# SBUF placement of the prologue staging buffers relative to the main-loop buffers in the attention and FFN block

A Trainium2 kernel in raw Bass, reviewed for correctness before it was run.

## The reference

~~~python
import numpy as np
import jax
import jax.numpy as jnp
def _softmax(x, axis=-1):
    return jax.nn.softmax(x, axis=axis)
def _gelu(x):
    return jax.nn.gelu(x, approximate=True)
def _silu(x):
    return jax.nn.silu(x)
def _sigmoid(x):
    return jax.nn.sigmoid(x)
def _layernorm(x, axis=-1, eps=1e-05):
    m = jnp.mean(x, axis=axis, keepdims=True)
    v = jnp.var(x, axis=axis, keepdims=True)
    return (x - m) / jnp.sqrt(v + eps)
def _scatter_add(tgt, idx, src, axis=0):
    return tgt.at[idx].add(src)
def _segment_sum(src, seg, n):
    return jax.ops.segment_sum(src, seg, n)
kernel_name = 'mk_prb_d1_jaxref_r8_7d2ec1'
def setup_inputs(seed: int=0):
    np.random.seed(seed)
    _w = jnp.asarray
    def _L0_attn_setup():
        import jax, jax.numpy as jnp
        import numpy as np
        B, T, C = (2, 256, 256)
        N_HEAD, N_KV, HEAD_DIM = (32, 8, 64)
        REPEATS = N_HEAD // N_KV
        WINDOW = 128
        ROPE_BASE = 10000.0
        def _rope(q, k):
            D = q.shape[-1]
            inv_freq = 1.0 / ROPE_BASE ** (jnp.arange(0, D, 2, dtype=jnp.float32) / D)
            ang = jnp.arange(q.shape[2], dtype=jnp.float32)[:, None] * inv_freq[None, :]
            cos = jnp.concatenate([jnp.cos(ang), jnp.cos(ang)], axis=-1)
            sin = jnp.concatenate([jnp.sin(ang), jnp.sin(ang)], axis=-1)
            def rot_half(x):
                x1, x2 = jnp.split(x, 2, axis=-1)
                return jnp.concatenate([-x2, x1], axis=-1)
            def apply(x):
                return x * cos + rot_half(x) * sin
            return (apply(q), apply(k))
        key = jax.random.key(seed)
        ks = jax.random.split(key, 5)
        s = 0.02
        return {'x': jax.random.normal(ks[0], (B, T, C), jnp.float32), 'Wq': jax.random.normal(ks[1], (C, N_HEAD * HEAD_DIM), jnp.float32) * s, 'Wk': jax.random.normal(ks[2], (C, N_KV * HEAD_DIM), jnp.float32) * s, 'Wv': jax.random.normal(ks[3], (C, N_KV * HEAD_DIM), jnp.float32) * s, 'Wo': jax.random.normal(ks[4], (N_HEAD * HEAD_DIM, C), jnp.float32) * s}
    _L0_attn_in = _L0_attn_setup()
    def _L0_ffn_setup():
        import jax, jax.numpy as jnp
        import numpy as np
        HIDDEN = 256
        INTER = 1024
        SCALE = 64.0
        def fwht(x):
            orig_shape = x.shape
            n = orig_shape[-1]
            x = x.reshape(-1, n)
            h = 1
            while h < n:
                x = x.reshape(-1, n // (2 * h), 2, h)
                a, b = (x[:, :, 0, :], x[:, :, 1, :])
                x = jnp.stack([a + b, a - b], axis=2).reshape(-1, n)
                h *= 2
            return (x / jnp.sqrt(jnp.asarray(n, x.dtype))).reshape(orig_shape)
        key = jax.random.key(seed)
        ks = jax.random.split(key, 8)
        inp = jax.random.normal(ks[0], (4, 256, HIDDEN), dtype=jnp.float32)
        SU_ug = jnp.where(jax.random.bernoulli(ks[1], 0.5, (HIDDEN,)), 1.0, -1.0).astype(jnp.float32)
        SU_dp = jnp.where(jax.random.bernoulli(ks[2], 0.5, (INTER,)), 1.0, -1.0).astype(jnp.float32)
        Wscale_ug = jax.random.uniform(ks[3], (2 * INTER,), jnp.float32, 0.5, 1.5)
        Wscale_dp = jax.random.uniform(ks[4], (HIDDEN,), jnp.float32, 0.5, 1.5)
        W_up = jax.random.normal(ks[5], (INTER, HIDDEN), dtype=jnp.float32) * 0.02
        W_gate = jax.random.normal(ks[6], (INTER, HIDDEN), dtype=jnp.float32) * 0.02
        W_down = jax.random.normal(ks[7], (HIDDEN, INTER), dtype=jnp.float32) * 0.02
        return {'input': inp, 'SU_ug': SU_ug, 'SU_dp': SU_dp, 'Wscale_ug': Wscale_ug, 'Wscale_dp': Wscale_dp, 'W_up': W_up, 'W_gate': W_gate, 'W_down': W_down}
    _L0_ffn_in = _L0_ffn_setup()
    _d = {'L0_attn_x': _L0_attn_in['x'], 'L0_attn_Wq': _L0_attn_in['Wq'], 'L0_attn_Wk': _L0_attn_in['Wk'], 'L0_attn_Wv': _L0_attn_in['Wv'], 'L0_attn_Wo': _L0_attn_in['Wo'], 'L0_ffn_SU_ug': _L0_ffn_in['SU_ug'], 'L0_ffn_SU_dp': _L0_ffn_in['SU_dp'], 'L0_ffn_Wscale_ug': _L0_ffn_in['Wscale_ug'], 'L0_ffn_Wscale_dp': _L0_ffn_in['Wscale_dp'], 'L0_ffn_W_up': _L0_ffn_in['W_up'], 'L0_ffn_W_gate': _L0_ffn_in['W_gate'], 'L0_ffn_W_down': _L0_ffn_in['W_down']}
    _x0 = _d['L0_attn_x']
    _d['L0_attn_x'] = jax.random.normal(jax.random.fold_in(jax.random.key(seed), 1), (8, 512, 256), dtype=_x0.dtype)
    del _x0
    return _d
def reference(L0_attn_x, L0_attn_Wq, L0_attn_Wk, L0_attn_Wv, L0_attn_Wo, L0_ffn_SU_ug, L0_ffn_SU_dp, L0_ffn_Wscale_ug, L0_ffn_Wscale_dp, L0_ffn_W_up, L0_ffn_W_gate, L0_ffn_W_down):
    def _L0_attn_ref(x, Wq, Wk, Wv, Wo):
        import jax, jax.numpy as jnp
        import numpy as np
        B, T, C = (2, 256, 256)
        N_HEAD, N_KV, HEAD_DIM = (32, 8, 64)
        REPEATS = N_HEAD // N_KV
        WINDOW = 128
        ROPE_BASE = 10000.0
        def _rope(q, k):
            D = q.shape[-1]
            inv_freq = 1.0 / ROPE_BASE ** (jnp.arange(0, D, 2, dtype=jnp.float32) / D)
            ang = jnp.arange(q.shape[2], dtype=jnp.float32)[:, None] * inv_freq[None, :]
            cos = jnp.concatenate([jnp.cos(ang), jnp.cos(ang)], axis=-1)
            sin = jnp.concatenate([jnp.sin(ang), jnp.sin(ang)], axis=-1)
            def rot_half(x):
                x1, x2 = jnp.split(x, 2, axis=-1)
                return jnp.concatenate([-x2, x1], axis=-1)
            def apply(x):
                return x * cos + rot_half(x) * sin
            return (apply(q), apply(k))
        Bx, Tx, Cx = x.shape
        q = (x @ Wq).reshape(Bx, Tx, N_HEAD, HEAD_DIM).transpose(0, 2, 1, 3)
        k = (x @ Wk).reshape(Bx, Tx, N_KV, HEAD_DIM).transpose(0, 2, 1, 3)
        v = (x @ Wv).reshape(Bx, Tx, N_KV, HEAD_DIM).transpose(0, 2, 1, 3)
        q, k = _rope(q, k)
        qg = q.reshape(Bx, N_KV, REPEATS, Tx, HEAD_DIM)
        scale = 1.0 / jnp.sqrt(jnp.float32(HEAD_DIM))
        scores = jnp.einsum('bgrtd,bgsd->bgrts', qg, k) * scale
        i = jnp.arange(Tx)[:, None]
        j = jnp.arange(Tx)[None, :]
        allowed = (j <= i) & (i - j < WINDOW)
        scores = jnp.where(allowed, scores, -jnp.inf)
        attn = jax.nn.softmax(scores.astype(jnp.float32), axis=-1).astype(q.dtype)
        out = jnp.einsum('bgrts,bgsd->bgrtd', attn, v)
        out = out.reshape(Bx, N_HEAD, Tx, HEAD_DIM).transpose(0, 2, 1, 3).reshape(Bx, Tx, N_HEAD * HEAD_DIM)
        return out @ Wo
    def _L0_ffn_ref(input, SU_ug, SU_dp, Wscale_ug, Wscale_dp, W_up, W_gate, W_down):
        import jax, jax.numpy as jnp
        import numpy as np
        HIDDEN = 256
        INTER = 1024
        SCALE = 64.0
        def fwht(x):
            orig_shape = x.shape
            n = orig_shape[-1]
            x = x.reshape(-1, n)
            h = 1
            while h < n:
                x = x.reshape(-1, n // (2 * h), 2, h)
                a, b = (x[:, :, 0, :], x[:, :, 1, :])
                x = jnp.stack([a + b, a - b], axis=2).reshape(-1, n)
                h *= 2
            return (x / jnp.sqrt(jnp.asarray(n, x.dtype))).reshape(orig_shape)
        n = SU_ug.shape[0]
        x = input.reshape(-1, n)
        x = fwht(x * SU_ug) / SCALE
        x_up = x @ W_up.T * (Wscale_ug[:INTER] * SCALE)
        x_gate = x @ W_gate.T * (Wscale_ug[INTER:] * SCALE)
        x = jax.nn.silu(x_gate) * x_up
        x = fwht(x * SU_dp) / SCALE
        x = x @ W_down.T * (Wscale_dp * SCALE)
        return x.reshape(input.shape)
    x = L0_attn_x
    xn = _layernorm(x, axis=-1)
    x = x + _L0_attn_ref(xn, L0_attn_Wq, L0_attn_Wk, L0_attn_Wv, L0_attn_Wo) + _L0_ffn_ref(xn, L0_ffn_SU_ug, L0_ffn_SU_dp, L0_ffn_Wscale_ug, L0_ffn_Wscale_dp, L0_ffn_W_up, L0_ffn_W_gate, L0_ffn_W_down)
    return x
_drawn_inputs = setup_inputs
def setup_inputs(seed=0):
    import zlib
    import numpy as np
    out = dict(_drawn_inputs(seed))
    spreads = {}
    factors = {'L0_attn_Wq': 8.0, 'L0_attn_Wk': 8.0, 'L0_ffn_Wscale_ug': 3.958, 'L0_ffn_Wscale_dp': 5.499}
    for name, (base, spread) in spreads.items():
        noise = np.random.default_rng([zlib.crc32(name.encode()), seed]).standard_normal(out[name].shape)
        drawn = base * np.exp(spread * noise) if base else spread * noise
        out[name] = jnp.asarray(drawn.astype(out[name].dtype))
    for name, factor in factors.items():
        out[name] = (out[name] * factor).astype(out[name].dtype)
    return out
~~~

## The kernel before

This version failed with a data race:

~~~text
RaceCondition: Single-core race (core 0)
WRITE(p_cur) without proper synchronization with prior op WRITE(gu_stage) that updates gu_in to 32, but this WRITE only waited on gu_in >= 0. Both are SDMA packets (numbered per (queue, engine) ring, over the whole run, in the order their producers registered them): prior is packets on HWDGE queue of SP (qSPDynamicHW) engines 0,1,2,3,4,5,6,7,8,9,10,11,12,13,14,15 (#4 on engine 0); current is packets on HWDGE queue of SP (qSPDynamicHW) engines 0,1,2,3,4,5,6,7,8,9,10,11,12,13,14,15 (#6 on engine 0): same ring (engine 0), but no packet from #4 up to (not including) #6 carries DMB or WB, and a bit [cut]
Prior Instruction I-58 :  SP DMACopy wait:S[kv_in]>=32 out=[dt.float32@gu_stage_set+2048:[[4096, 128], [1, 2048]]] in=[dt.float32@w_gate_up_set+262144:[[2048, 128], [1, 2048]]] queue=qSPDynamicHW mode=Copy oob_is_err=True cce_op=AluOpType.bypass single_packet=False ant_dge_precooked=True  update:S[gu_in]+=16
Current Instruction I-60 :  SP DMACopy out=[dt.float32@p_cur_set:[[1024, 128], [1, 1024]]] in=[dt.float32@scale_gate_up_set:[[0, 128], [1, 1024]]] queue=qSPDynamicHW mode=Copy oob_is_err=True cce_op=AluOpType.bypass single_packet=False ant_dge_precooked=True  update:S[scales_in]+=16
~~~

Parts that the change does not touch are left out, as marked.

~~~python
import concourse.bass as bass
from concourse import mybir
from contextlib import ExitStack
def attention_and_ffn_block(
    nc: bass.Bass,
    x: bass.AP,
    wq: bass.AP,
    wk: bass.AP,
    wv: bass.AP,
    wo: bass.AP,
    su_in: bass.AP,
    su_mid: bass.AP,
    scale_gate_up: bass.AP,
    scale_down: bass.AP,
    w_gate_up: bass.AP,
    w_down: bass.AP,
    cos: bass.AP,
    sin: bass.AP,
    hadamard: bass.AP,
    identity: bass.AP,
    out: bass.AP,
):
    fp32 = mybir.dt.float32
    f32r = mybir.dt.float32r
    i8 = mybir.dt.int8
    ALU = mybir.AluOpType
    ACT = mybir.ActivationFunctionType
    AX = mybir.AxisListType
    P = 128
    BATCH, T, C = x.shape
    NH, NKV, D = 32, 8, 64
    HALF = D // 2
    REP = NH // NKV
    CT = C // P
    TT = T // P
    F = w_down.shape[0]
    FT = F // P
    STEPS = NKV * TT
    EPS = 1e-5
    MASKED = -3.0e38
    KV_PER_TILE = P // HALF
    SIDES = NKV // KV_PER_TILE
    ROPE_JOBS = [("k", 0), ("q", 0), ("q", 1), ("q", 2), ("q", 3), ("q", 4), ("k", 1), ("q", 5), ("q", 6), ("q", 7)]
    JOBS = len(ROPE_JOBS)
    K_STACKED = 4 * 16
    Q_STACKED = REP * 2 * 16
    def job(kind, n):
        return ROPE_JOBS.index((kind, n))
    NEXT = 1
    LAST_SLOT = STEPS + 2
    ROPE_SLOTS = {("q", 4, 0): (3, 4), ("k", 1, 0): (8, 9), ("q", 5, 0): (12, 13),
                  ("q", 6, 0): (16, 17), ("q", 7, 0): (20, 21), ("k", 0, NEXT): (28, 29)}
    NORM_SLOT = 24
    def rope_jobs(n, stage):
        return [what for what, slots in ROPE_SLOTS.items() if slots[stage] == n]
    def fillers(n):
        found = []
        if n < TT - 1:
            found.append(("v", 0, n + 1, 0))
        for part in range(2):
            found += [(kind, m, part, ahead) for kind, m, ahead in rope_jobs(n, part)]
        if n in (STEPS, STEPS + 1):
            found.append(("q", 0, n - STEPS, NEXT))
        if n >= TT + 2 and n % TT >= 2:
            found.append(("wo", n // TT - 1, n % TT - 2, 0))
        if n == NORM_SLOT + 1:
            found += [("x", 0, c, NEXT) for c in range(CT)]
        return found
    FIRST_USES = [("x", 0, 0, 0), ("x", 0, 1, 0), ("k", 0, 0, 0), ("k", 0, 1, 0), ("q", 0, 0, 0), ("q", 0, 1, 0)]
    USES = []
    HIDDEN_AFTER = {0: [0, 1], 1: [2, 3], 2: [4, 5], 3: [6, 7]}
    for n in range(4):
        for j in HIDDEN_AFTER[n]:
            if n and j == HIDDEN_AFTER[n][0]:
                USES += [("q", n, 0, 0), ("gate", j, 0, 0), ("q", n, 1, 0), ("up", j, 0, 0)]
            else:
                USES += [("gate", j, 0, 0), ("up", j, 0, 0)]
    USES.append(("v", 0, 0, 0))
    for n in range(LAST_SLOT + 1):
        USES += fillers(n)
    USES.append(("wo", NKV - 1, 1, 0))
    NUSES = len(USES)
    assert NUSES % 2 == 0 and len(set(USES)) == NUSES
    def place(turn, *what):
        if turn is None:
            u = FIRST_USES.index(what)
            return u % 2, u + 1
        u = USES.index(what)
        return u % 2, len(FIRST_USES) + turn * NUSES + u + 1
    def first(row):
        return type(row) is int
    def masks_upto(n):
        return 2 * (n + 1) - (n // TT + 1)
    MASKS = masks_upto(STEPS - 1)
    def stacked(b, g, semaphores, each):
        return semaphores[g % 2], (b * (NKV // 2) + g // 2 + 1) * each
    ctx = ExitStack()
    with ctx:
        def sb(name, shape, dt=fp32):
            return ctx.enter_context(nc.sbuf_tensor(name, shape, dt))
        def sem(name):
            return ctx.enter_context(nc.semaphore(name))
        wq_p = [sb(f"wq_{s}", [P, CT, NH * D], f32r) for s in ("hi", "lo")]
        wk_p = [sb(f"wk_{s}", [P, CT, NKV * D], f32r) for s in ("hi", "lo")]
        wv_p = [sb(f"wv_{s}", [P, CT, NKV * D], f32r) for s in ("hi", "lo")]
        wgu_p = [sb(f"wgu_{s}", [P, CT, 2 * F], f32r) for s in ("hi", "lo")]
        wd_sb = sb("wd_sb", [P, FT, C])
        wo_sb = sb("wo_sb", [P, NH * D // P, C])
        cos_sb = sb("cos_sb", [P, T])
        sin_sb = sb("sin_sb", [P, T])
        ident = sb("ident", [P, P])
        later_key = sb("later_key", [P, REP, P], i8)
        masked = sb("masked", [P, 1])
        su_in_sb = sb("su_in_sb", [P, CT])
        su_mid_sb = sb("su_mid_sb", [P, FT])
        x_in = sb("x_in", [P, TT, C])
        acc = sb("acc", [P, TT, C])
        stats = sb("stats", [P, TT, 6])
        moments = sb("moments", [P, TT, 2])
        spare = sb("spare", [P, 1])
        var_eps = sb("var_eps", [P, TT])
        std = sb("std", [P, TT])
        rstd = sb("rstd", [P, TT])
        xt_p = [sb(f"xt_{s}", [P, CT, T], f32r) for s in ("hi", "lo")]
        v_sb = sb("v_sb", [P, TT, NKV * D])
        prod = sb("prod", [P, 4, T])
        with ExitStack() as prologue:
            wq_stage = prologue.enter_context(nc.sbuf_tensor("wq_stage", [P, CT, NH * D], fp32))
            gu_stage = prologue.enter_context(nc.sbuf_tensor("gu_stage", [P, CT, 2 * F], fp32))
            down_stage = prologue.enter_context(nc.sbuf_tensor("down_stage", [P, FT * C], fp32))
        qy = sb("qy", [P, 2, 2, T])
        q_stack = sb("q_stack", [P, 2, REP // 2, T])
        k_stack = sb("k_stack", [P, 2, T])
        ky = sb("ky", [P, 2, T])
        negmax = sb("negmax", [P, 2, REP])
        rowsum = sb("rowsum", [P, 2, REP])
        rinv = sb("rinv", [P, 2, REP])
        e_sb = sb("e_sb", [P, 2, REP, P])
        pt_sb = sb("pt_sb", [P, REP, P])
        p_cur = sb("p_cur", [P, 2, REP, P])
        p_prev = sb("p_prev", [P, 2, REP, P])
        o_t = sb("o_t", [P, REP // 2, T])
        xn = prod[:, 0:2, :].rearrange("p a (t c) -> p (a t) c", c=C)
        silu_sb = pt_sb[:, :, :].rearrange("p r q -> p (r q)")
        h_sb = [p_cur[:, n, :, :].rearrange("p r q -> p (r q)") for n in range(2)]
        kv_stage = v_sb[:, :, :].rearrange("p a t -> p (a t)")
        wd_stage = [down_stage[:, :], kv_stage]
        scale_gu_b = [t[:, :, :, :].rearrange("p a r q -> p (a r q)") for t in (p_cur, p_prev)]
        folded = e_sb[:, :, :, :].rearrange("p a r q -> p a (r q)")
        scale_d_b = o_t[:, 0, 0:C]
        had = o_t[:, 1, 0:2 * P].rearrange("p (s n) -> p s n", s=2)
        S = ctx.enter_context(nc.psum_tensor("S", [P, 2, 2, 2, 2 * P], fp32))
        TR = ctx.enter_context(nc.psum_tensor("TR", [P, REP, P], fp32))
        O = ctx.enter_context(nc.psum_tensor("O", [P, 512], fp32))
        PROJ = ctx.enter_context(nc.psum_tensor("PROJ", [P, 2, 512], fp32))
        S4 = S[:, :, :, :, :].rearrange("p a b h k -> p (a b) (h k)")
        def s_heads(n, which):
            return S[:, n % 2, :, :, which * P:(which + 1) * P].rearrange("p b h k -> p (b h) k")
        consts_in = sem("consts_in")
        kv_in = sem("kv_in")
        wq_in = [sem("wq_in0"), sem("wq_in1")]
        gu_in = sem("gu_in")
        wd_in = sem("wd_in")
        wo_in = sem("wo_in")
        scales_in = sem("scales_in")
        const_done = sem("const_done")
        w_hi = sem("w_hi")
        w_lo = sem("w_lo")
        su_done = sem("su_done")
        fold_ready = sem("fold_ready")
        fold_scaled = sem("fold_scaled")
        fold_hi = sem("fold_hi")
        fold_lo = sem("fold_lo")
        butterfly = sem("butterfly")
        wd_done = sem("wd_done")
        x_loaded = sem("x_loaded")
        stats_done = sem("stats_done")
        moments_done = sem("moments_done")
        var_done = sem("var_done")
        std_done = sem("std_done")
        rstd_done = sem("rstd_done")
        xn_done = sem("xn_done")
        acc_init = sem("acc_init")
        xt_hi_done = sem("xt_hi_done")
        xt_done = sem("xt_done")
        proj_ready = sem("proj_ready")
        v_done = sem("v_done")
        prod_done = sem("prod_done")
        rotated = sem("rotated")
        q_stacked = [sem("q_stacked0"), sem("q_stacked1")]
        k_stacked = [sem("k_stacked0"), sem("k_stacked1")]
        silu_done = sem("silu_done")
        h_done = sem("h_done")
        down_done = sem("down_done")
        ffn_added = sem("ffn_added")
        s_ready = sem("s_ready")
        s_folded = sem("s_folded")
        max_done = sem("max_done")
        exp_done = sem("exp_done")
        rinv_done = sem("rinv_done")
        norm_done = sem("norm_done")
        t_ready = sem("t_ready")
        t_copied = sem("t_copied")
        p_masked = sem("p_masked")
        pv_done = sem("pv_done")
        o_copied = sem("o_copied")
        wo_added = sem("wo_added")
        out_stored = sem("out_stored")
        waited = {e: sem(f"waited_{e}") for e in ("sp", "pool", "dve")}
        def wait_apart(eng, name, semaphore, value):
            eng.wait_ge(semaphore, value)
            eng.sem_inc(waited[name], 1)
        block = ctx.enter_context(nc.Block())
        CONSTS = 6
        @block.sync
        def _(sp):
            tiles = lambda w: w.rearrange("(c p) n -> p c n", p=P)
            sp.dma_start(x_in[:, :, :], x[0, :, :].rearrange("(t p) c -> p t c", p=P)).then_inc(x_loaded, 16)
            for a, w in enumerate((wk, wv)):
                sp.dma_start(kv_stage[:, a * CT * NKV * D:(a + 1) * CT * NKV * D].rearrange("p (c n) -> p c n", c=CT),
                             tiles(w)).then_inc(kv_in, 16)
            sp.wait_ge(x_loaded, 16)
            sp.dma_start(gu_stage[:, 0, :], w_gate_up[0:P, :]).then_inc(gu_in, 16)
            sp.wait_ge(kv_in, 32)
            sp.dma_start(gu_stage[:, 1, :], w_gate_up[P:2 * P, :]).then_inc(gu_in, 16)
            sp.dma_start(wd_stage[0].rearrange("p (f c) -> p f c", f=FT),
                         w_down.rearrange("(f p) c -> p f c", p=P)).then_inc(wd_in, 16)
            for n in range(2):
                sp.dma_start(scale_gu_b[n], scale_gate_up[n:n + 1, :].partition_broadcast(P)
                              ).then_inc(scales_in, 16)
            sp.dma_start(scale_d_b, scale_down.partition_broadcast(P)).then_inc(scales_in, 16)
            sp.wait_ge(gu_in, CT * 16)
            for c in range(CT):
                sp.dma_start(wq_stage[:, c, :], wq[c * P:(c + 1) * P, :]).then_inc(wq_in[c], 16)
            sp.wait_ge(wq_in[0], 16)
            sp.dma_start(wo_sb[:, :, :], wo.rearrange("(m p) c -> p m c", p=P)).then_inc(wo_in, 16)
            sp.wait_ge(fold_ready, CT * 4)
            sp.wait_ge(butterfly, 6)
            with sp.Fori(0, BATCH) as b:
                def stack_k(n):
                    side, j = divmod(n, KV_PER_TILE)
                    wait_apart(sp, "sp", rotated, (b * JOBS + job("k", side) + 1) * 2)
                    if n >= 2:
                        wait_apart(sp, "sp", s_ready, b * STEPS + TT * (n - 1))
                    for quad in range(4):
                        sp.dma_start(k_stack[HALF * quad:HALF * (quad + 1), n % 2, :],
                                     ky[HALF * j:HALF * (j + 1), quad % 2, :]).then_inc(k_stacked[n % 2], 16)
                def stack_q(n):
                    wait_apart(sp, "sp", rotated, (b * JOBS + job("q", n) + 1) * 2)
                    if n >= 2:
                        wait_apart(sp, "sp", s_ready, b * STEPS + TT * (n - 1))
                    for r in range(REP):
                        for part in range(2):
                            at = D * (r // 2) + HALF * part
                            sp.dma_start(q_stack[at:at + HALF, n % 2, r % 2, :],
                                         qy[HALF * r:HALF * (r + 1), n % 2, part, :]
                                         ).then_inc(q_stacked[n % 2], 16)
                stack_k(0)
                stack_q(0)
                wait_apart(sp, "sp", acc_init, b + 1)
                sp.dma_start(x_in[:, :, :],
                             x[bass.ds((b + 1) % BATCH, 1), :, :].rearrange("o (t p) c -> p (o t) c", p=P)
                             ).then_inc(x_loaded, 16)
                stack_q(1)
                stack_k(1)
                for n in range(2, NKV):
                    order = (stack_q, stack_k) if n == KV_PER_TILE else (stack_k, stack_q)
                    for stack in order:
                        stack(n)
                wait_apart(sp, "sp", wo_added, (b + 1) * 2 * NKV + 2 * NKV)
                sp.dma_start(out[bass.ds(b, 1), :, :].rearrange("o (t p) c -> p (o t) c", p=P),
                             acc[:, :, :]).then_inc(out_stored, 16)
            sp.wait_ge(x_loaded, 16 * (BATCH + 1))
            sp.wait_ge(out_stored, 16 * (BATCH + 1))
        @block.gpsimd
        def _(pool):
            pool.sem_inc(out_stored, 16)
            nc.gpsimd.memset(masked[:, :], MASKED).then_inc(const_done, 1)
            nc.gpsimd.memset(later_key[:, :, :], 1).then_inc(const_done, 1)
            pool.wait_ge(const_done, 2)
            nc.gpsimd.affine_select(out=later_key[:, :, :], in_=later_key[:, :, :], compare_op=ALU.is_gt,
                                    fill=0.0, base=0, pattern=[[0, REP], [1, P]],
                                    channel_multiplier=-1).then_inc(const_done, 1)
            def rotate(row, kind, n):
                if kind == "q" and n >= 2:
                    pool.wait_ge(*stacked(row, n - 2, q_stacked, Q_STACKED))
                if kind == "k" and (n or not first(row)):
                    prior, last = (row, KV_PER_TILE) if n else (row - 1, NKV)
                    for m in (2, 1):
                        pool.wait_ge(*stacked(prior, last - m, k_stacked, K_STACKED))
                pool.wait_ge(prod_done, row * 2 * JOBS + 2 * job(kind, n) + 2)
                y = qy[:, n % 2, :, :] if kind == "q" else ky[:, :, :]
                nc.gpsimd.tensor_tensor(y[:, 0, :], prod[:, 0, :], prod[:, 2, :], ALU.subtract
                                        ).then_inc(rotated, 1)
                nc.gpsimd.tensor_tensor(y[:, 1, :], prod[:, 3, :], prod[:, 1, :], ALU.add
                                        ).then_inc(rotated, 1)
            rotate(0, "k", 0)
            pool.wait_ge(wd_in, 16)
            pool.wait_ge(w_lo, 1)
            for level in range(3):
                src, dst = wd_stage[level % 2], wd_stage[(level + 1) % 2]
                h = 1 << level
                v_src = src.rearrange("p (a two h c) -> p a two (h c)", two=2, h=h, c=C)
                v_dst = dst.rearrange("p (a two h c) -> p a two (h c)", two=2, h=h, c=C)
                if level:
                    pool.wait_ge(butterfly, 2 * level)
                nc.gpsimd.tensor_tensor(v_dst[:, :, 0, :], v_src[:, :, 0, :], v_src[:, :, 1, :], ALU.add
                                        ).then_inc(butterfly, 1)
                nc.gpsimd.tensor_tensor(v_dst[:, :, 1, :], v_src[:, :, 0, :], v_src[:, :, 1, :], ALU.subtract
                                        ).then_inc(butterfly, 1)
            with pool.Fori(0, BATCH) as b:
                def mask(n):
                    if n >= 2:
                        pool.wait_ge(pv_done, b * STEPS + n - 1)
                    wait_apart(pool, "pool", t_copied, b * STEPS + n + 1)
                    nc.gpsimd.affine_select(out=p_cur[:, n % 2, :, :], in_=pt_sb[:, :, :], compare_op=ALU.is_ge,
                                            fill=0.0, base=0, pattern=[[0, REP], [1, P]],
                                            channel_multiplier=-1).then_inc(p_masked, 1)
                    if n % TT:
                        nc.gpsimd.affine_select(out=p_prev[:, n % 2, :, :], in_=pt_sb[:, :, :],
                                                compare_op=ALU.is_gt, fill=0.0, base=0,
                                                pattern=[[0, REP], [-1, P]],
                                                channel_multiplier=1).then_inc(p_masked, 1)
                rotate(b, "q", 0)
                pool.wait_ge(x_loaded, b * 16 + 16)
                wait_apart(pool, "pool", out_stored, b * 16 + 16)
                nc.gpsimd.tensor_copy(acc[:, :, :], x_in[:, :, :]).then_inc(acc_init, 1)
                for n in range(1, 4):
                    rotate(b, "q", n)
                for n in range(STEPS + 2):
                    if n >= 2:
                        mask(n - 2)
                    for kind, m, ahead in rope_jobs(n, 1):
                        rotate(b + ahead, kind, m)
        @block.scalar
# ... lines 336 to 741 left out
def kernel(**inputs):
# ... lines 743 to 746 left out
    NH, NKV, D, T = 32, 8, 64, 512
    C = a["L0_attn_x"].shape[2]
    F = a["L0_ffn_W_down"].shape[1]
    H, REP, FT = D // 2, NH // NKV, F // 128
# ... lines 751 to 759 left out
    cos = np.tile(np.cos(angle).astype(f4).T, (4, 1))
    sin = np.tile(np.sin(angle).astype(f4).T, (4, 1))
# ... lines 762 to 773 left out
    for name, v in named.items():
        v = np.ascontiguousarray(v)
        arrays[name] = v
        args.append(nc.dram_tensor(name, v.shape, mybir.dt.from_np(v.dtype), kind="ExternalInput").ap())
    shape = a["L0_attn_x"].shape
    args.append(nc.dram_tensor("out", shape, mybir.dt.float32, kind="ExternalOutput").ap())
# ... lines 780 to 783 left out
~~~

## The change

The prologue stages raw `wq`, gate/up and down weights in SBUF, gives that memory back, and lets later buffers reuse it. The change reserves a further 4096 fp32 per partition, `staging_rest`, straight after `ky`. `qy`, `q_stack`, `k_stack`, `ky` and the reserve then cover the whole staging area. Buffers used as prologue scratch (`p_cur`, `p_prev`, `e_sb`, `o_t`) therefore no longer share bytes with weights that are still arriving or being read.

~~~diff
--- before.py
+++ after.py
@@ -131,8 +131,9 @@
         qy = sb("qy", [P, 2, 2, T])
         q_stack = sb("q_stack", [P, 2, REP // 2, T])
         k_stack = sb("k_stack", [P, 2, T])
         ky = sb("ky", [P, 2, T])
+        staging_rest = sb("staging_rest", [P, 4096])
         negmax = sb("negmax", [P, 2, REP])
         rowsum = sb("rowsum", [P, 2, REP])
         rinv = sb("rinv", [P, 2, REP])
         e_sb = sb("e_sb", [P, 2, REP, P])
~~~

## The check

The check is the build for the chip, then a run in the instruction-level simulator with its race detector on. The run must end, and the outputs must be finite and agree with the reference within bounds. The ways it can end:

A. it passes
B. a data race: two accesses to the same memory (SBUF, PSUM or DRAM) that nothing orders, a PSUM bank conflict among them
C. a semaphore race: a wait that different increments can meet, or an increment or clear that is not ordered with a wait and can change what the wait sees
D. deadlock or hang: instructions wait on each other for ever, whether the build finds the cycle, the simulator stops, or the run times out
E. NaN or inf turns up in an output or on the way
F. wrong values: finite, but they differ from the reference by more than the check allows
G. a read of memory that was never written or still holds another tile's data, or an access out of bounds
H. the build refuses the kernel: no space, an operand or instruction that the hardware rules do not allow, or a check of the builder such as low-precision accumulation
I. the chip stops the program with an error

## The review, before the run

**Layout, in KiB per partition from the start of staging**
- `wq_stage` is 0–16, `gu_stage` 16–32 and `down_stage` 32–40.
- On top of it, `qy` is 0–8, `q_stack` 8–16, `k_stack` 16–20 and `ky` 20–24.
- Before the change, 96 bytes of statistics followed, then `e_sb` from about 24, `pt_sb` from 28, `p_cur` from 30, `p_prev` from 34 and `o_t` from 38.
- `p_cur` thus crossed the end of `gu_stage[:, 1, :]`, which is the reported race. `folded` (in `e_sb`), `scale_gu_b[1]` and `scale_d_b` also lay over staging.
- The new tensor is 16 KiB, and 24 + 16 = 40. All those aliases now start past staging. The reported race and its siblings are closed.

**Space.** Tensors before staging take about 141 KiB, staging 40 KiB, and `e_sb`, `pt_sb`, `p_cur`, `p_prev`, `o_t` 18 KiB. The total is about 199.5 KiB with the small tensors. The Trainium skill's SBUF page leaves about 208 KiB usable on trn2, so it fits. PSUM is untouched: 4 + 1 + 1 + 2 = 8 banks.

**What still shares bytes**
- `qy` and `q_stack` over `wq_stage`: the first write is `rotate(b, "q", 0)`, behind `prod_done`. That needs a q projection contracting over both `CT` tiles, and `wq_in[c]` suggests a split per tile. Probably ordered.
- `k_stack` over `gu_stage[:, 0, 0:1024]`: SP runs `sp.wait_ge(fold_ready, CT * 4)` before its loop. Ordered if `fold_ready` counts the matmuls that read the stage.
- `ky` over `gu_stage[:, 0, 1024:2048]`: the first writer is Pool, in `rotate(0, "k", 0)`, before the loop and before the butterfly. With `kind == "k"`, `n == 0` and an integer row, `if kind == "k" and (n or not first(row))` is false. Its only wait is `prod_done >= 2`. Pool has no visible wait on `fold_ready` or `gu_in`.

The `ky` case is safe only if the elided TensorE or VectorE program finishes all gate/up fold reads before the first K product. The visible order hints otherwise. SP loads `x`, `wk` and `wv` first and holds the second gate/up tile behind `kv_in`. Pool puts K rotation ahead of the `wd_in` wait, which makes sense if K is ready early. SP's own `fold_ready` wait would be redundant if `rotated >= 2` already implied the fold. If the fold runs after K, Pool overwrites gate/up columns that TensorE still has to read. The spacer sits after `ky`, so it does not move it.

**Checked and found sound**
- `down_stage` now aliases only the unused reserve. Butterfly levels wait `2 * level`, and the last level lands in `kv_stage`.
- `q_stacked` receives 8 × 16 = 128 per head and `k_stacked` 4 × 16 = 64, matching `Q_STACKED` and `K_STACKED`.
- `rotated` gains 2 per job, and Pool's issue order equals `ROPE_JOBS`, including next-row K at slot 29.
- `ky` reuse waits for both parities of `k_stacked`: heads 2 and 3, or 6 and 7 of the previous row.
- `x_loaded` ends at 16 × 9. `out_stored` ends at 16 × 9, counting Pool's initial increment.
- `p_cur` reuse waits `pv_done >= b * STEPS + n - 1`, the right count for two slots.
- `staging_rest` is never read, so its unwritten bytes do no harm.
- Shapes, dtypes and arithmetic do not change.

**Not provable here.** `wo_added` is awaited with an offset of `2 * NKV` whose source is not visible. The earlier run stopped in the prologue, so that run did not exercise the later code.

**Least trust:** `rotate(0, "k", 0)` writing `ky` over gate/up staging with no visible fold wait.

A 37%, B 45%, C 3%, D 4%, E 2%, F 4%, G 2%, H 2%, I 1%

Forecast: B.

## The result

The version failed with a data race.

~~~text
RaceCondition: Single-core race (core 0)
WRITE(ky) without proper synchronization with prior op READ(gu_stage) which is PE instruction #25, but this WRITE is only synchronized with PE instructions through #20.
Prior Instruction I-2103 :  PE Matmult out=[dt.float32@S_set+1024:[[2048, 128], [1, 512]]] in=[dt.float32@gu_stage_set+1024:[[4096, 128], [1, 512]], dt.float32@o_t_set+512:[[1024, 128], [1, 128]]] start_tensor_calc=True stop_tensor_calc=False tile_size=(128, 128) tile_position=(0, 0) 
Current Instruction I-319 :  PL TensorTensor wait:S[prod_done]>=2 out=[dt.float32@ky_set:[[1024, 128], [1, 512]]] in=[dt.float32@prod_set:[[2048, 128], [1, 512]], dt.float32@prod_set+1024:[[2048, 128], [1, 512]]] op=AluOpType.subtract  update:S[rotated]++1
~~~

## The repair

A later version passed the same check. Against the failing version:

~~~diff
--- before.py
+++ after.py
@@ -125,20 +125,20 @@
         v_sb = sb("v_sb", [P, TT, NKV * D])
         prod = sb("prod", [P, 4, T])
         with ExitStack() as prologue:
             wq_stage = prologue.enter_context(nc.sbuf_tensor("wq_stage", [P, CT, NH * D], fp32))
             gu_stage = prologue.enter_context(nc.sbuf_tensor("gu_stage", [P, CT, 2 * F], fp32))
             down_stage = prologue.enter_context(nc.sbuf_tensor("down_stage", [P, FT * C], fp32))
         qy = sb("qy", [P, 2, 2, T])
         q_stack = sb("q_stack", [P, 2, REP // 2, T])
         k_stack = sb("k_stack", [P, 2, T])
+        staging_rest = sb("staging_rest", [P, 5120])
         ky = sb("ky", [P, 2, T])
-        staging_rest = sb("staging_rest", [P, 4096])
         negmax = sb("negmax", [P, 2, REP])
         rowsum = sb("rowsum", [P, 2, REP])
         rinv = sb("rinv", [P, 2, REP])
         e_sb = sb("e_sb", [P, 2, REP, P])
         pt_sb = sb("pt_sb", [P, REP, P])
         p_cur = sb("p_cur", [P, 2, REP, P])
         p_prev = sb("p_prev", [P, 2, REP, P])
         o_t = sb("o_t", [P, REP // 2, T])
         xn = prod[:, 0:2, :].rearrange("p a (t c) -> p (a t) c", c=C)
~~~

## Why

**The fault.** `ky` lies on bytes of `gu_stage`, and nothing makes Pool's first write of `ky` wait for TensorE's reads of those bytes.

Counted in fp32 per partition from the start of staging, `wq_stage` is 0–4096, `gu_stage` is 4096–8192 and `down_stage` is 8192–10240. The `ExitStack` then gives that memory back. The next tensors take it in order: `qy` 0–2048, `q_stack` 2048–4096, `k_stack` 4096–5120, `ky` 5120–6144.

The tool message agrees element for element. The read is `gu_stage_set+1024:[[4096, 128], [1, 512]]`, which is `gu_stage[:, 0, 1024:1536]`, or 5120–5632 in that count. The write is `ky_set:[[1024, 128], [1, 512]]`, which is `ky[:, 0, :]`, also 5120–5632. The other operand, `o_t_set+512` with 128 columns, is `had[:, 0, :]`, so the reader is a Hadamard matmul of the weight fold.

**The missing order.** The writer is the `ALU.subtract` in `rotate(0, "k", 0)`, which Pool runs ahead of its loop. With `kind == "k"`, `n == 0` and an integer row, both conditional waits are skipped. What remains is `pool.wait_ge(prod_done, row * 2 * JOBS + 2 * job(kind, n) + 2)`, which is `prod_done >= 2`, the wait in the message. By the message, that wait orders the write after PE instructions through #20. The fold matmul is #25. SP has `sp.wait_ge(fold_ready, CT * 4)` before its own loop; no shown line gives Pool such a wait before this write.

**What the change did.** It put `staging_rest` (4096) after `ky`. That moved `p_cur`, `p_prev`, `e_sb` and `o_t` past 10240, and the run no longer reports the earlier race on `p_cur`. It left `ky` where it was. The lines before `ky` and Pool's wait are the same in both versions, so the `ky` hazard was already in the earlier one, whose run reported another race.

**The repair.** It moves the reserve in front of `ky` and enlarges it to 5120. `k_stack` ends at 5120, and 5120 + 5120 = 10240, so `ky` now begins exactly where staging ends. This is a cure: Pool's write and TensorE's read no longer touch the same bytes, so they need no order. The check passed with it.

Both halves of the edit matter. The move alone, at 4096, would put `ky` at 9216–10240, inside `down_stage`. SP fills that by DMA, and Pool waits for `wd_in` only after `rotate(0, "k", 0)` (not run). The buffers after `ky` all move up by 1024 fp32, or 4 KiB; that is a side effect and repairs nothing further.

A Pool wait on `fold_ready` before `rotate(0, "k", 0)` is another possible repair (not run). If `fold_ready` counts the matmuls that read the stage, it would hold K rotation until those reads had finished. Whether it could close a cycle depends on lines left out.

**Not settled.** `ky[:, 1, :]` covers `gu_stage[:, 0, 1536:2048]` and had the same lack of a visible wait, but the message names only the first write. The TensorE program is left out, so what #20 and the instructions between it and #25 do is not shown. Whether the DMA into `gu_stage[:, 0, :]` was ordered against `ky` is not shown either.

## On a chip

The hazard is real on a chip: the Trainium skill's architecture overview says that engines run independently and that unsynchronised access to the same memory is a true hazard. If Pool wrote after the weights had arrived and before the fold matmul read them, that matmul would read rotated K values in place of gate/up weights and give wrong results. Which of the two would come first on a chip is not shown.

## The review in hindsight

The review was right, in the letter and in the cause. The deciding step was to list what still shared bytes after the change, rather than stop once the reported race was closed. It placed "`ky` over `gu_stage[:, 0, 1024:2048]`", worked out that "Its only wait is `prod_done >= 2`", and saw that "The spacer sits after `ky`, so it does not move it." The message names that buffer pair and that wait.

TensorE's order was left out, so the review inferred it. It argued that SP's `fold_ready` wait would be redundant if the K rotation already implied the fold, and that Pool rotates K ahead of its `wd_in` wait. PE #20 against #25 bears the inference out. Its verdict "Probably ordered" on `qy` and `q_stack` over `wq_stage` also holds: the repaired version keeps that overlap and passes.

## What to carry to other kernels

When a buffer is placed over released staging memory, compute its offset and list every earlier reader and writer of those bytes. Then find the wait that orders its very first write after them, because waits meant for later trips are often skipped on the first. A spacer moves what is allocated after it and leaves what was allocated before it in place, so check both where it stands and whether its size reaches the end of staging. When one overlap race is repaired, go through the other aliases of the same region before trusting the fix.
